# A change to a kernel

A Trainium2 kernel in raw Bass. Each change is traced through the code before it is run; then its result is given, and at the end why.

## The inputs

From the reference program:

~~~python
kernel_name = 'mk_sandwich_d2_jaxref_r8_8a5b8b'
~~~

The reference program's inputs, by name, type and shape:

~~~text
L0_attn_x: float32 [2, 512, 512]
L0_attn_Win: float32 [64, 512]
L0_attn_bin: float32 [64]
L0_attn_ln1_w: float32 [4, 64]
L0_attn_ln1_b: float32 [4, 64]
L0_attn_phz_re: float32 [4, 64]
L0_attn_phz_im: float32 [4, 64]
L0_attn_lc_re: float32 [4, 64]
L0_attn_lc_im: float32 [4, 64]
L0_attn_sc_lin: float32 [4, 64]
L0_attn_ln2_w: float32 [4, 64]
L0_attn_ln2_b: float32 [4, 64]
L0_attn_W1: float32 [4, 256, 64]
L0_attn_b1: float32 [4, 256]
L0_attn_W2: float32 [4, 64, 256]
L0_attn_b2: float32 [4, 64]
L0_attn_lnl_w: float32 [64]
L0_attn_lnl_b: float32 [64]
L0_attn_Wout: float32 [512, 64]
L0_attn_bout: float32 [512]
L0_ffn_packed_weight: int32 [512, 256]
L0_ffn_block_scales: float32 [512, 32]
L0_ffn_global_scale: float32 [1]
L0_ffn_lora_A: float32 [16, 512]
L0_ffn_lora_B: float32 [512, 16]
L1_attn_in_proj_w: float32 [512, 2048]
L1_attn_conv_w: float32 [1024, 4]
L1_attn_conv_b: float32 [1024]
L1_attn_x_proj_w: float32 [64, 1024]
L1_attn_dt_proj_w: float32 [1024, 32]
L1_attn_dt_bias: float32 [1024]
L1_attn_A_log: float32 [1024, 16]
L1_attn_D_param: float32 [1024]
L1_attn_out_proj_w: float32 [512, 1024]
L1_attn_dt_ln_w: float32 [32]
L1_attn_B_ln_w: float32 [16]
L1_attn_C_ln_w: float32 [16]
L1_ffn_w1: float32 [1792, 512]
L1_ffn_w1_scale: float32 [14, 4]
L1_ffn_w3: float32 [1792, 512]
L1_ffn_w3_scale: float32 [14, 4]
L1_ffn_w2: float32 [512, 1792]
L1_ffn_w2_scale: float32 [4, 14]
~~~

## The kernel

This version passes the check below. Parts that the changes do not touch are left out, as marked.

~~~python
from contextlib import ExitStack
import concourse.bass as bass
from concourse import mybir
F32 = mybir.dt.float32
I32 = mybir.dt.int32
ALU = mybir.AluOpType
ACT = mybir.ActivationFunctionType
AX_X = mybir.AxisListType.X
P = 128
W = 512
TOK = 1024
SEQ = 512
CH = 256
NCHUNK = TOK // CH
TB = CH // P
KT = W // P
DEPTH, DIM, DFF = 4, 64, 256
DIN, NS, RK = 1024, 16, 32
CT = DIN // P
HCT = CT // 2
INTER = 1792
NJ = INTER // P
SLOTS = 3
UNITS = 2 * NS
DRING = 4
BRING = 3
FINE, COARSE = 32, 16
CST = {}
# ... lines 29 to 35 left out
NCST = _at
WP = {}
# ... lines 38 to 40 left out
    _at += _n
NWP = _at
NLW = DIN
AT = {
    0: ["Q.h11", "Q.w10", "R.attn_out", "F.last_hide", "Q.g12"],
    1: ["R.a_norm", "F.last_act", "Q.w11", "Q.h12", "P.z0"],
    2: ["F.last_ffn", "R.x1", "P.gate0", "Q.g13", "P.z1"],
    3: ["F.last_cen1", "R.xn", "F.last_var1", "P.gate1", "Q.w12", "Q.h13", "P.z2"],
    4: ["P.gate2", "Q.w13", "P.z3", "R.turn_xn", "Q.y_done"],
    5: ["P.gate3", "P.turn_y0"],
    6: ["Q.y_stats", "P.turn_y1", "R.ffn0", "Q.result"],
    7: ["R.ffn1"],
    8: ["R.f_stats", "P.out0"],
    9: ["R.x2", "P.out1"],
    10: ["R.x2n", "P.out2"],
    11: ["P.out3", "R.turn_x2"],
    12: ["P.o_stats", "R.in0"],
    13: ["P.x3", "R.in1"],
    14: ["P.x3n", "R.conv0", "R.in2"],
    15: ["P.turn_x3", "R.conv1", "R.in3"],
    16: ["R.conv2", "P.g0"],
    17: ["P.h0", "R.conv3", "P.g1"],
    18: ["P.w0", "P.h1", "R.x_proj"],
    19: ["P.w1", "R.ms", "P.g2"],
    20: ["P.h2", "R.norm_bc", "P.g3"],
    21: ["P.w2", "P.h3", "R.turn_bc", "P.g4"],
    22: ["P.w3", "P.h4", "R.dt0"],
    23: ["P.w4", "P.g5", "R.dt1"],
    24: ["P.h5", "P.g6", "R.dt_log"],
    25: ["P.w5", "P.h6", "R.skip0", "P.g7"],
    26: ["P.w6", "P.h7", "R.skip1", "R.dtx", "P.g8"],
    27: ["P.w7", "P.h8"],
    28: ["P.w8", "P.g9"],
    29: ["P.h9", "P.g10"],
    30: ["P.w9", "P.h10"],
    31: ["P.g11"],
}
def pieces(k, u):
    for name in AT[u]:
        who, what = name.split(".")
        c = k + {"R": 1, "P": -1, "Q": -2, "F": 1}[who]
        if 0 <= c < NCHUNK and (who != "F" or c == 0):
            yield what, c
ROUND0 = [("cen2", "Y"), ("cen1", "X"), ("var2", "Y"), ("var1", "X"), ("sig1", "X"), ("turn", "X"), ("hide", "Y"),
          ("scan", "X"), ("act", "Y"), ("add", "X"), ("ffn", "Y")]
ORDER0 = []
for _r in range(2 * DEPTH + 2):
    for _what, _who in ROUND0:
# ... lines 89 to 96 left out
UNPACK = 32
UNPACK_AT = ("var1", "var2", "sig1", "hide", "act")
LORA_AT = (("sig1", 3, 1), ("hide", 3, 0), ("scan", 3, 1), ("act", 3, 0))
RSTD_OF = {"a_norm": ("r1", 0), "x1": ("r2", 1), "f_stats": ("r3", 2), "x2": ("r4", 3),
           "o_stats": ("p5", 4), "x3": ("p6", 5), "y_stats": ("p7", 6)}
def parts(what):
    name = what.rstrip("0123456789")
    return name, int(what[len(name):] or 0)
SEGS = [(0, RK), (RK, RK + NS), (RK + NS, RK + 2 * NS)]
ROUNDS = range(-1, NCHUNK + 2)
def build(nc, a, out):
    ctx = ExitStack()
    with ctx:
        def sb(name, shape, dt=F32):
            return ctx.enter_context(nc.sbuf_tensor(name, shape, dt))
        def sem(name):
            return ctx.enter_context(nc.semaphore(name))
        PS = ctx.enter_context(nc.psum_tensor("PS", [P, 8, 512], F32))
        TR = (0, 1)
        MMB = (2, 3)
        GUB = (4, 5)
        YAB = (6, 7)
# ... lines 119 to 123 left out
        XR = sb("XR", [P, TOK // P, W])
        HT = sb("HT", [P, 2, KT, CH])
        XF = sb("XF", [P, KT, CH])
        LR = sb("LR", [P, TB, W])
        LP = sb("LP", [P, TB, W])
# ... lines 129 to 131 left out
        DT = sb("DT", [P, 2, CT, CH])
        DTX = sb("DTX", [P, 2, CT, CH])
        XI = sb("XI", [P, CT, CH + 4])
        XC = sb("XC", [P, CT, CH])
        TH = sb("TH", [P, 2, CH])
        Y = sb("Y", [P, 2, TB, DIN])
        BB = sb("BB", [P, 2, 2, CH])
        DA = sb("DA", [P, DRING, HCT, CH])
        DBX = sb("DBX", [P, BRING, HCT, CH])
        H = sb("H", [P, 2, HCT, CH])
        HC = sb("HC", [P, UNITS, HCT])
        G = sb("G", [P, 2, W])
        GT = sb("GT", [P, 2, CH])
        HJ = sb("HJ", [P, 2, CH])
        SP = sb("SP", [P, TB, 64])
        SPN = sb("SPN", [P, 2, TB, 64])
        DR = sb("DR", [48, CH])
        HN = sb("HN", [P, SEQ])
        BS = sb("BS", [P, 8, TB, 6])
        MV = sb("MV", [P, 8, TB, 2])
        VE = sb("VE", [P, 8, TB])
        RS = sb("RS", [P, 8, TB])
        MS = sb("MS", [P, 3, TB])
        MSR = sb("MSR", [P, 3, TB])
        half = sb("half", [P, 8])
        NA = sb("NA", [P, P])
# ... lines 158 to 161 left out
        COS = Y[:, 0, :, :].rearrange("p a (b t) -> p (a b) t", t=SEQ)
        SIN = Y[:, 1, :, :].rearrange("p a (b t) -> p (a b) t", t=SEQ)
# ... lines 164 to 169 left out
        UR, VI, HB = (wk2[:, i, :] for i in range(3))
        xi4 = XI[:, :, :].rearrange("p c t -> p (c t)")
# ... lines 172 to 177 left out
        FR = sb("FR", [P, DEPTH, FINE + 1])
        FI = sb("FI", [P, DEPTH, FINE + 1])
        CR = sb("CR", [P, DEPTH, COARSE + 1])
        CI = sb("CI", [P, DEPTH, COARSE + 1])
        tt4 = [xi4[:, i * 512:(i + 1) * 512] for i in range(4)]
        pz = sb("pz", [P, 16, DEPTH])
        b1n = sb("b1n", [P, 8])
        def C(name, i=None):
            lo, hi = CST[name]
            return cst[:, lo:hi] if i is None else cst[:, lo + i:lo + i + 1]
# ... lines 188 to 201 left out
        wsc = nc.dram_tensor("w_scaled", (NJ, P, 1536), F32, kind="Internal").ap()
        b_rows = nc.dram_tensor("b_rows", (NCHUNK, NS, CH), F32, kind="Internal").ap()
# ... lines 204 to 223 left out
        readers = [("xt0_copied", i + 1) for i in range(8)]
        readers += [("weff_ready", i + 1) for i in range(4)]
        for k in ROUNDS:
            for n in range(UNITS):
                for what, c in pieces(k, n):
# ... lines 229 to 236 left out
                        readers += [("yt", 4 * c + 2 * i + h + 1) for h in range(2)]
                    elif name == "ffn":
                        readers.append(("ffn0_copied", TB * c + i + 1))
                    elif name == "out" and i % 2 == 0:
                        readers.append(("out_copied", TB * c + i // 2 + 1))
                    elif what == "turn_x2":
                        readers += [("ht", TB * c + tb + 1) for tb in range(TB)]
                    elif what == "turn_x3":
# ... lines 245 to 256 left out
        def bank(name, value):
            return PS[:, MMB[mm_index[(name, value)] % 2], :]
        stream, last_use = [], {}
        for k in ROUNDS:
            for n in range(UNITS):
                for what, c in pieces(k, n):
                    name, i = parts(what)
                    uses = {"z": [("ip", c, 2 + i // 2)], "in": [("ip", c, i // 2)], "g": [("w", c, i)],
                            "w": [("w", c, i)], "out": [("op", c, 0), ("op", c, 1)] if i == 0 else [("op", c, i % 2)]
                            }.get(name, [])
                    for it in uses:
                        if it not in last_use:
# ... lines 269 to 271 left out
        def loaded(kind, c, i):
            q = item[(kind, c, i)]
            return q % SLOTS, s[f"ld{q % SLOTS}"], 16 * (q // SLOTS + 1)
        def freed(kind, c, i):
            q = item[(kind, c, i)]
            return s[f"free{q % SLOTS}"], q // SLOTS + 1
        def in_done(c, m):
            return freed("ip", c, m // 2) if m % 2 else (s["in_prod"], 2 * c + m // 2 + 1)
        def z_done(c, i):
            return freed("ip", c, 2 + i // 2) if i % 2 else (s["z_prod"], 2 * c + i // 2 + 1)
        def out_done(c, tb):
            return freed("op", c, 1) if tb else (s["out_prod"], c + 1)
        NB = [PS[:, h, 0:CH] for h in range(2)]
        VB = [PS[:, h, CH:2 * CH] for h in range(2)]
        HID = [PS[:, 4 + 2 * h:6 + 2 * h, :].rearrange("p b (f t) -> p b f t", f=2) for h in range(2)]
        def half_cols(h):
            return slice(h * CH, (h + 1) * CH)
        block = ctx.enter_context(nc.Block())
        @block.sync
        def _(sp):
# ... lines 292 to 319 left out
            def fetch(q):
                kind, c, i = stream[q]
                if q >= SLOTS:
                    sp.wait_ge(*freed(*stream[q - SLOTS]))
                dst = ring[:, q % SLOTS, :]
                src = {"ip": a["ip"], "op": a["op"], "w": wsc}[kind][i]
                if kind == "w":
                    dst = dst[:, 0:1536]
                sp.dma_start(dst, src).then_inc(s[f"ld{q % SLOTS}"], 16)
            def spread_b(c, m):
                g = 8 * c + m
                if m == 0:
                    sp.wait_ge(s["b_stored"], 16 * (c + 1))
                if g >= 2:
                    sp.wait_ge(s["dbx"], 4 * (g - 1))
                sp.dma_start(BB[:, g % 2, :, :], b_rows[c, 2 * m:2 * m + 2, :][None, :, :].to_broadcast((P, 2, CH))
                             ).then_inc(s[f"bb{g % 2}"], 16)
# ... lines 337 to 340 left out
            for k in ROUNDS:
                for u in range(UNITS):
                    if 0 <= k < NCHUNK and u % 4 == 0 and u // 4 + 2 < NS // 2:
                        spread_b(k, u // 4 + 2)
                    for what, c in pieces(k, u):
                        if what == "turn_bc":
                            sp.wait_ge(s["dr"], c + 1)
                            sp.dma_start(b_rows[c], DR[RK:RK + NS, :]).then_inc(s["b_stored"], 16)
                        if what == "g11" or (what == "dtx" and c == 0):
                            n = c + 2 if what == "g11" else 0
                            if n < NCHUNK:
                                spread_b(n, 0)
                                spread_b(n, 1)
                        if what == "dtx" and c == 1:
                            spread_b(1, 0)
                            spread_b(1, 1)
                    while q < len(stream) and last_use[stream[q - SLOTS]] <= (k, u):
                        fetch(q)
                        q += 1
                    for what, c in pieces(k, u):
                        if what == "result":
                            sp.wait_ge(s["result"], TB * (c + 1))
                            sp.dma_start(out.rearrange("(n p) v -> p n v", p=P)[:, TB * c:TB * c + TB, :],
                                         XR[:, TB * c:TB * c + TB, :]).then_inc(s["stored_out"], 16)
            while q < len(stream):
                fetch(q)
                q += 1
            sp.wait_ge(s["stored_out"], 16 * NCHUNK)
        @block.tensor
        def _(pe):
            def turn(dst, src, srcs=4):
                for i in range(srcs):
                    last = pe.transpose(dst[:, i * P:(i + 1) * P], src(i), ident)
                return last
            def free(name, value):
                i = mm_index[(name, value)]
                if i >= 2:
                    pe.wait_ge(s[readers[i - 2][0]], readers[i - 2][1])
# ... lines 379 to 424 left out
            def scan_turn(g):
                pe.wait_ge(s["states"], g + 1)
                for tb in range(TB):
                    if g >= 1:
                        pe.wait_ge(s["y_sum"], 2 * (g - 1) + tb + 1)
                    turn(PS[:, TR[tb], :], lambda i: H[:, g % 2, i, tb * P:(tb + 1) * P]
                         ).then_inc(s["turned_h"], 1)
            for k in ROUNDS:
                for u in range(UNITS):
                    if 0 <= k < NCHUNK:
                        scan_turn(UNITS * k + u)
                    for what, c in pieces(k, u):
# ... lines 437 to 530 left out
                        elif name == "turn_y":
                            for h in range(2):
                                r = 4 * c + 2 * i + h + 1
                                pe.wait_ge(s["gated"], 4 * c + 2 * h + i + 1)
                                free("yt", r)
                                turn(bank("yt", r), lambda e: Y[:, c % 2, i, h * 512 + e * P:h * 512 + (e + 1) * P]
                                     ).then_inc(s["turned_y"], 1)
                        elif name == "out":
                            tb, h = i // 2, i % 2
                            if h == 0:
                                free("out_copied", TB * c + tb + 1)
                            slot, ld, v = loaded("op", c, h)
# ... lines 543 to 583 left out
        def _(act):
            step = [0]
            def link(ins):
                step[0] += 1
                ins.then_inc(s["act_step"], 1)
                act.wait_ge(s["act_step"], step[0])
# ... lines 590 to 634 left out
            def decays(g):
                k, u = g // UNITS, g % UNITS
                n, h = u // 2, u % 2
                if u == 0:
                    act.wait_ge(s["dt_ready"], k + 1)
                    if k == 0:
                        act.wait_ge(s["na_exp"], 1)
                if g >= DRING:
                    act.wait_ge(s["states"], g - DRING + 1)
                for i in range(HCT):
                    ct = HCT * h + i
                    last = act.activation(DA[:, g % DRING, i, :], DT[:, k % 2, ct, :], ACT.Exp,
                                          scale=NA[:, ct * NS + n:ct * NS + n + 1])
                last.then_inc(s["decay"], 1)
            for k in ROUNDS:
                for u in range(UNITS):
# ... lines 651 to 656 left out
                    for what, c in pieces(k, u):
# ... lines 658 to 703 left out
                        elif what in ("dt0", "dt1"):
# ... lines 705 to 708 left out
                            for m in (2 * i, 2 * i + 1):
                                act.wait_ge(s["dt_prod"], 4 * c + m + 1)
                                src = bank("dt_split", 4 * c + m + 1)
                                for e in range(2):
# ... lines 713 to 715 left out
                                    last = act.activation(DT[:, c % 2, ct, :], src[:, e * CH:(e + 1) * CH],
                                                          ACT.Relu, bias=C("dt_bias", ct))
                                last.then_inc(s["dt_split"], 1)
                        elif what == "dt_log":
                            act.wait_ge(s["dt_split"], 4 * (c + 1))
                            link(act.activation(XI[:, :, 3:3 + CH], XI[:, :, 3:3 + CH], ACT.Exp, scale=-1.0))
                            act.activation(XI[:, :, 3:3 + CH], XI[:, :, 3:3 + CH], ACT.Ln, bias=1.0
                                           ).then_inc(s["dt_log"], 1)
                        elif name == "skip":
                            for h in range(2):
                                r = 4 * c + 2 * i + h + 1
# ... lines 727 to 731 left out
                        elif name == "z":
                            r = 4 * c + i + 1
                            act.wait_ge(*z_done(c, i))
                            if r > 2:
                                act.wait_ge(s["gated"], r - 2)
                            act.activation(G[:, r % 2, :], bank("z_read", r), ACT.Tanh, scale=0.5
                                           ).then_inc(s["z_tanh"], 1)
                        elif name == "turn_y":
                            for h in range(2):
                                r = 4 * c + 2 * i + h + 1
                                act.wait_ge(s["turned_y"], r)
                                if r == 4 * c + 1:
                                    d = min(c + 1, NCHUNK - 1)
                                    act.wait_ge(s["skip_prod"], 4 * (d + 1))
                                    act.wait_ge(s["dtx"], d + 1)
                                act.activation(XC[:, HCT * h:HCT * h + HCT, i * P:(i + 1) * P],
                                               bank("yt", r).rearrange("p (k t) -> p k t", k=HCT),
                                               ACT.Copy).then_inc(s["yt"], 1)
                        elif name == "out" and i % 2:
                            tb = i // 2
                            act.wait_ge(*out_done(c, tb))
                            if c and tb == 0:
                                act.wait_ge(s["result"], TB * c)
                            if c == 0 and tb == 0:
                                act.wait_ge(s["weff_ready"], 4)
                            act.activation(LP[:, tb, :], bank("out_copied", TB * c + tb + 1), ACT.Copy
                                           ).then_inc(s["out_copied"], 1)
                        elif what == "turn_x3":
                            for tb in range(TB):
                                act.wait_ge(s["turned_x3"], TB * c + tb + 1)
                                if c and tb == 0:
                                    act.wait_ge(s["gu_prod"], NJ * c)
                                act.activation(XF[:, :, tb * P:(tb + 1) * P],
                                               bank("xf", TB * c + tb + 1).rearrange("p (k t) -> p k t", k=KT),
                                               ACT.Copy).then_inc(s["xf"], 1)
                        elif name == "g":
                            g = NJ * c + i
# ... lines 769 to 772 left out
                                           ).then_inc(s["gate_tanh"], 1)
                        elif what == "y_done":
                            act.wait_ge(*freed("w", c, NJ - 1))
                            act.wait_ge(s["turned_x3"], TB * (c + 1))
                            for tb in range(TB):
                                act.activation(LP[:, tb, :], PS[:, YAB[tb], :], ACT.Copy).then_inc(s["y_copied"], 1)
        @block.gpsimd
        def _(pool):
            step = [0]
            def link(ins):
                step[0] += 1
                ins.then_inc(s["pool_step"], 1)
                pool.wait_ge(s["pool_step"], step[0])
            link(pool.memset(half[:, :], -0.5))
            pool.memset(cv[:, :, :], 0.0)
            link(pool.memset(HC[:, :, :], 0.0))
            pool.wait_ge(s["cst_in"], 16)
            def rstd(st, v, dst, src, n, done):
                pool.wait_ge(s[st], v)
                pool.tensor_tensor(dst, src, half[:, 0:n], ALU.pow).then_inc(s[done], 1)
# ... lines 793 to 812 left out
            last.then_inc(s["diag_ready"], 1)
            pool.wait_ge(s["misc_in"], 48)
            for j in range(NJ):
                pool.wait_ge(s[f"pw{j % SLOTS}"], 16 * (j // SLOTS + 1))
                w = ring[:, j % SLOTS, 0:1536].rearrange("p (q m) -> p q m", q=12)
                pool.tensor_tensor(w, w, scb[:, 12 * j:12 * j + 12][:, :, None].to_broadcast((P, 12, P)), ALU.mult
                                   ).then_inc(s["scaled"], 1)
            def inputs(g):
                k, u = g // UNITS, g % UNITS
                n, h = u // 2, u % 2
                pair = 8 * k + n // 2
                if u == 0:
                    pool.wait_ge(s["dtx"], k + 1)
                if u % 4 == 0:
                    pool.wait_ge(s[f"bb{pair % 2}"], 16 * (pair // 2 + 1))
                if g >= BRING:
                    pool.wait_ge(s["states"], g - BRING + 1)
                pool.tensor_tensor(DBX[:, g % BRING, :, :], DTX[:, k % 2, HCT * h:HCT * h + HCT, :],
                                   BB[:, pair % 2, n % 2, :][:, None, :].to_broadcast((P, HCT, CH)), ALU.mult
                                   ).then_inc(s["dbx"], 1)
            def keep(g):
                pool.wait_ge(s["states"], g + 1)
                pool.tensor_copy(HC[:, g % UNITS, :], H[:, g % 2, :, CH - 1]).then_inc(s["state_kept"], 1)
            for k in ROUNDS:
                for u in range(UNITS):
# ... lines 838 to 844 left out
                    for what, c in pieces(k, u):
                        if what in RSTD_OF:
                            kind, i = RSTD_OF[what]
                            rstd(kind + "_stats", c + 1, RS[:, i, :], VE[:, i, :], TB, kind + "_rstd")
                        elif what == "in0":
                            if c:
                                pool.wait_ge(s["dt_ready"], c)
                            pool.tensor_scalar(XI[:, :, 0:3], cv[:, :, :], 0.0 if c % 2 == 0 else 1.0, None, ALU.mult
                                               ).then_inc(s["carry"], 1)
                        elif what == "x_proj":
                            pool.wait_ge(s["conv"], 4 * (c + 1))
                            pool.tensor_copy(cv[:, :, :], XI[:, :, CH:CH + 3]).then_inc(s["tail_kept"], 1)
                        elif what == "ms":
                            rstd("ms", c + 1, MSR[:, :, :].rearrange("p a b -> p (a b)"),
                                 MS[:, :, :].rearrange("p a b -> p (a b)"), 3 * TB, "ms_rstd")
        @block.vector
        def _(dve):
            step = [0]
            def mark(ins):
                step[0] += 1
                ins.then_inc(s["dve_step"], 1)
            def settle():
                dve.wait_ge(s["dve_step"], step[0])
            def link(ins):
                mark(ins)
                settle()
            def tt(o, x, y, op):
                return dve.tensor_tensor(o, x, y, op)
            def ts(o, x, s1, s2, op0, op1=None):
                return dve.tensor_scalar(o, x, s1, s2, op0) if op1 is None else dve.tensor_scalar(o, x, s1, s2, op0, op1)
            def stt(o, x, sc, y, op0, op1):
                return dve.scalar_tensor_tensor(o, x, sc, y, op0, op1)
            def stats(src, i, eps, done):
                for tb in range(TB):
                    mark(dve.bn_stats(BS[:, i, tb, :], src(tb)))
                settle()
                for tb in range(TB):
                    mark(dve.bn_aggr(MV[:, i, tb, :], BS[:, i, tb, :]))
                settle()
                ts(VE[:, i, :], MV[:, i, :, 1], eps, None, ALU.add).then_inc(s[done], 1)
            def normalise(dst, src, i, tb):
                return ts(dst, src, MV[:, i, tb, 0:1], RS[:, i, tb:tb + 1], ALU.subtract, ALU.mult)
# ... lines 887 to 934 left out
            def powers(R, I, top):
                m = 1
                while m < top:
                    bc = (P, DEPTH, m)
                    cmul((R[:, :, m + 1:2 * m + 1], I[:, :, m + 1:2 * m + 1]),
                         (R[:, :, 1:m + 1], I[:, :, 1:m + 1]),
                         (R[:, :, m:m + 1].to_broadcast(bc), I[:, :, m:m + 1].to_broadcast(bc)), (DEPTH, m))
                    m *= 2
# ... lines 943 to 1049 left out
            def scan(g):
                k, u = g // UNITS, g % UNITS
                dve.wait_ge(s["decay"], g + 1)
                dve.wait_ge(s["dbx"], g + 1)
                if g >= 2:
                    dve.wait_ge(s["turned_h"], 2 * (g - 1))
                    dve.wait_ge(s["state_kept"], g - 1)
                for i in range(HCT):
                    first = HC[:, u, i:i + 1] if k % 2 else 0.0
                    last = dve.tensor_tensor_scan(H[:, g % 2, i, :], DA[:, g % DRING, i, :], DBX[:, g % BRING, i, :],
                                                  first, ALU.mult, ALU.add)
                last.then_inc(s["states"], 1)
            def add_y(g):
                k, u = g // UNITS, g % UNITS
                n, h = u // 2, u % 2
                if u == 0:
                    dve.wait_ge(s["skip_copied"], 4 * (k + 1))
                for tb in range(TB):
                    dve.wait_ge(s["turned_h"], 2 * g + tb + 1)
                    if u >= 2:
                        dve.wait_ge(s["y_sum"], 2 * (g - 2) + tb + 1)
                    y = Y[:, k % 2, tb, 512 * h:512 * h + 512]
                    cn = SPN[:, k % 2, tb, 48 + n:49 + n]
                    stt(y, PS[:, TR[tb], :], cn, y, ALU.mult, ALU.add).then_inc(s["y_sum"], 1)
            def norm_and_add(src, i, c, stat):
                for tb in range(TB):
                    mark(normalise(src[:, tb, :], src[:, tb, :], i, tb))
                settle()
                for tb in range(TB):
                    x = XR[:, TB * c + tb, :]
                    mark(tt(x, x, src[:, tb, :], ALU.add))
                settle()
                stats(lambda tb: XR[:, TB * c + tb, :], i + 1, 1e-5, stat)
            for k in ROUNDS:
                for u in range(UNITS):
# ... lines 1085 to 1090 left out
                    for what, c in pieces(k, u):
# ... lines 1092 to 1145 left out
                        elif what == "ms":
# ... lines 1147 to 1152 left out
                            link(ts(MS[:, 0, :], MS[:, 0, :], 1.0 / RK, 1e-6, ALU.mult, ALU.add))
                            ts(MS[:, 1:3, :], MS[:, 1:3, :], 1.0 / NS, 1e-6, ALU.mult, ALU.add).then_inc(s["ms"], 1)
                        elif what == "norm_bc":
                            dve.wait_ge(s["ms_rstd"], c + 1)
                            for e, (lo, hi) in enumerate(SEGS):
                                for tb in range(TB):
                                    stt(SPN[:, c % 2, tb, lo:hi], SP[:, tb, lo:hi], MSR[:, e, tb:tb + 1],
                                        rmsb[:, lo:hi], ALU.mult, ALU.mult).then_inc(s["spn"], 1)
                        elif what == "dtx":
                            dve.wait_ge(s["dt_log"], c + 1)
                            tt(DT[:, c % 2, :, :], DT[:, c % 2, :, :], XI[:, :, 3:3 + CH], ALU.add
                               ).then_inc(s["dt_ready"], 1)
                            dve.wait_ge(s["dt_ready"], c + 1)
                            tt(DTX[:, c % 2, :, :], DT[:, c % 2, :, :], XC[:, :, :], ALU.mult).then_inc(s["dtx"], 1)
                        elif name == "gate":
                            h, tb = i // 2, i % 2
                            r = 4 * c + i + 1
                            dve.wait_ge(s["z_tanh"], r)
                            stt(G[:, r % 2, :], G[:, r % 2, :], 1.0, bank("z_read", r), ALU.add, ALU.mult
                                ).then_inc(s["z_read"], 1)
                            dve.wait_ge(s["z_read"], r)
                            if i == 0:
                                dve.wait_ge(s["y_sum"], 2 * UNITS * (c + 1))
                            y = Y[:, c % 2, tb, 512 * h:512 * h + 512]
                            stt(y, G[:, r % 2, :], 0.5, y, ALU.mult, ALU.mult).then_inc(s["gated"], 1)
                        elif what == "o_stats":
                            dve.wait_ge(s["out_copied"], TB * (c + 1))
                            stats(lambda tb: LP[:, tb, :], 4, 1e-5, "p5_stats")
                        elif what == "x3":
                            dve.wait_ge(s["p5_rstd"], c + 1)
                            norm_and_add(LP, 4, c, "p6_stats")
                        elif what == "x3n":
                            dve.wait_ge(s["p6_rstd"], c + 1)
                            for tb in range(TB):
                                normalise(LP[:, tb, :], XR[:, TB * c + tb, :], 5, tb).then_inc(s["x3n"], 1)
                        elif name == "h":
                            g = NJ * c + i
# ... lines 1190 to 1192 left out
                            if g >= 2:
                                dve.wait_ge(*freed("w", (g - 2) // NJ, (g - 2) % NJ))
                            stt(HJ[:, g % 2, :], GT[:, g % 2, :], 0.5, PS[:, GUB[g % 2], CH:2 * CH],
                                ALU.mult, ALU.mult).then_inc(s["hj"], 1)
                        elif what == "y_stats":
                            dve.wait_ge(s["y_copied"], TB * (c + 1))
                            stats(lambda tb: LP[:, tb, :], 6, 1e-5, "p7_stats")
                        elif what == "result":
                            dve.wait_ge(s["p7_rstd"], c + 1)
                            for tb in range(TB):
                                mark(normalise(LP[:, tb, :], LP[:, tb, :], 6, tb))
                            settle()
                            for tb in range(TB):
                                x = XR[:, TB * c + tb, :]
                                tt(x, x, LP[:, tb, :], ALU.add).then_inc(s["result"], 1)
def kernel(**inputs):
    import numpy as np
    import concourse.bacc as bacc
    from concourse.bass_utils import run_bass_kernel_spmd
    v = {n: np.ascontiguousarray(np.asarray(x)) for n, x in inputs.items()}
    A0, F0, A1, F1 = "L0_attn_", "L0_ffn_", "L1_attn_", "L1_ffn_"
    def twice(m):
        m = m.reshape(-1, DIM).T
        return np.concatenate([m, m])
    def tiles(m):
        return m.reshape(CT, P, -1).transpose(1, 0, 2).reshape(P, -1)
    one = np.zeros((P, P), np.float32)
    one[:DIM, :DIM] = one[DIM:, DIM:] = 1.0 / DIM
    eye = np.eye(P, dtype=np.float32)
    c = {"ident": eye, "cen": eye - one, "avg": one, "eps": np.full((P, 1), 1e-5, np.float32),
         "bin": twice(v[A0 + "bin"]), "b1": v[A0 + "b1"].reshape(DEPTH * 2, P).T,
         "lnl_w": twice(v[A0 + "lnl_w"]), "lnl_b": twice(v[A0 + "lnl_b"]), "scl": twice(v[A0 + "sc_lin"]),
         "dt_bias": tiles(v[A1 + "dt_bias"]), "D": tiles(v[A1 + "D_param"]), "conv_b": tiles(v[A1 + "conv_b"]),
         "conv_w": tiles(v[A1 + "conv_w"]), "A_log": tiles(v[A1 + "A_log"])}
    for n in ("ln1_w", "ln1_b", "ln2_w", "ln2_b", "b2", "phz_re", "phz_im", "lc_re", "lc_im"):
        c[n] = twice(v[A0 + n])
    cst = np.concatenate([c[n].reshape(P, -1) for n in CST], axis=1)
    assert cst.shape == (P, NCST)
    w1 = v[A0 + "W1"].transpose(2, 0, 1).reshape(DIM, -1)
    w2 = v[A0 + "W2"].reshape(DEPTH, DIM, 2, P).transpose(3, 0, 2, 1).reshape(P, -1)
    wo = v[A0 + "Wout"].T
    win = v[A0 + "Win"].T.reshape(KT, P, DIM).transpose(1, 0, 2).reshape(P, -1)
    wp = np.concatenate([np.concatenate([wo, wo]), tiles(v[A1 + "x_proj_w"].T)], axis=1)
    assert wp.shape == (P, NWP)
    la = v[F0 + "lora_A"].reshape(16, 2, P, 2).transpose(0, 1, 3, 2).reshape(16, 4 * P)
    lw = v[A1 + "dt_proj_w"].T
    packed = v[F0 + "packed_weight"].astype(np.int32).T.reshape(2, P, W)
    ipw = v[A1 + "in_proj_w"].reshape(KT, P, 4, 512).transpose(2, 1, 0, 3).reshape(4, P, 2048)
    opw = v[A1 + "out_proj_w"].T.reshape(2, HCT, P, W).transpose(0, 2, 1, 3).reshape(2, P, 2048)
    g = v[F1 + "w1"].T.reshape(KT, P, NJ, P).transpose(2, 1, 0, 3).reshape(NJ, P, 512)
    u = v[F1 + "w3"].T.reshape(KT, P, NJ, P).transpose(2, 1, 0, 3).reshape(NJ, P, 512)
    d = v[F1 + "w2"].T.reshape(NJ, P, W)
    wq = np.concatenate([g, u, d], axis=2)
    sc = np.concatenate([v[F1 + "w1_scale"], v[F1 + "w3_scale"], v[F1 + "w2_scale"].T], axis=1).reshape(-1)
    arrays = {"cst": cst, "x": v[A0 + "x"].reshape(TOK, W), "wp": wp, "w1": np.concatenate([w1, w1]), "w2": w2,
              "win": win, "lw": lw, "la": la, "lb": v[F0 + "lora_B"].T, "packed": packed,
              "bs": v[F0 + "block_scales"].T, "gs": v[F0 + "global_scale"], "sc": sc, "bout": v[A0 + "bout"],
              "rms": np.concatenate([v[A1 + "dt_ln_w"], v[A1 + "B_ln_w"], v[A1 + "C_ln_w"]]),
              "ip": ipw, "op": opw, "wq": wq}
    arrays = {n: np.ascontiguousarray(x) for n, x in arrays.items()}
    nc = bacc.Bacc("TRN2", target_bir_lowering=False, num_devices=1)
    aps = {n: nc.dram_tensor(f"in_{n}", x.shape, mybir.dt.from_np(x.dtype), kind="ExternalInput").ap()
           for n, x in arrays.items()}
    out = nc.dram_tensor("out_0", (TOK, W), F32, kind="ExternalOutput").ap()
    build(nc, aps, out)
    r = run_bass_kernel_spmd(nc, [{f"in_{n}": x for n, x in arrays.items()}], core_ids=[0])
    return r.results[0]["out_0"].reshape(2, SEQ, W)
~~~

## The check

Each version is built for the chip and then run in the instruction-level simulator with its race detector on. The run must end, and the outputs must be finite and agree with the reference within bounds. A version can fail by a data race, a semaphore race, a deadlock, NaN or inf, wrong values, a read of memory that it has not written, or a refusal by the build. The simulator fills memory that was never written with NaN and refuses most reads of bytes that still belong to an earlier tile.

## Change 1, to the kernel above

~~~diff
--- before.py
+++ after.py
@@ -41,46 +41,44 @@
     _at += _n
 NWP = _at
 NLW = DIN
-AT = {
-    0: ["Q.h11", "Q.w10", "R.attn_out", "F.last_hide", "Q.g12"],
-    1: ["R.a_norm", "F.last_act", "Q.w11", "Q.h12", "P.z0"],
-    2: ["F.last_ffn", "R.x1", "P.gate0", "Q.g13", "P.z1"],
-    3: ["F.last_cen1", "R.xn", "F.last_var1", "P.gate1", "Q.w12", "Q.h13", "P.z2"],
-    4: ["P.gate2", "Q.w13", "P.z3", "R.turn_xn", "Q.y_done"],
-    5: ["P.gate3", "P.turn_y0"],
-    6: ["Q.y_stats", "P.turn_y1", "R.ffn0", "Q.result"],
-    7: ["R.ffn1"],
-    8: ["R.f_stats", "P.out0"],
-    9: ["R.x2", "P.out1"],
-    10: ["R.x2n", "P.out2"],
-    11: ["P.out3", "R.turn_x2"],
-    12: ["P.o_stats", "R.in0"],
-    13: ["P.x3", "R.in1"],
-    14: ["P.x3n", "R.conv0", "R.in2"],
-    15: ["P.turn_x3", "R.conv1", "R.in3"],
-    16: ["R.conv2", "P.g0"],
-    17: ["P.h0", "R.conv3", "P.g1"],
-    18: ["P.w0", "P.h1", "R.x_proj"],
-    19: ["P.w1", "R.ms", "P.g2"],
-    20: ["P.h2", "R.norm_bc", "P.g3"],
-    21: ["P.w2", "P.h3", "R.turn_bc", "P.g4"],
-    22: ["P.w3", "P.h4", "R.dt0"],
-    23: ["P.w4", "P.g5", "R.dt1"],
-    24: ["P.h5", "P.g6", "R.dt_log"],
-    25: ["P.w5", "P.h6", "R.skip0", "P.g7"],
-    26: ["P.w6", "P.h7", "R.skip1", "R.dtx", "P.g8"],
-    27: ["P.w7", "P.h8"],
-    28: ["P.w8", "P.g9"],
-    29: ["P.h9", "P.g10"],
-    30: ["P.w9", "P.h10"],
-    31: ["P.g11"],
-}
+BEFORE = {
+    "attn_out": 1.5, "a_norm": 2, "x1": 3, "xn": 4, "turn_xn": 6.4, "ffn0": 7.5, "ffn1": 8,
+    "f_stats": 9, "x2": 10, "x2n": 11, "turn_x2": 12,
+    "in0": 13.5, "in1": 14.5, "in2": 15.6, "in3": 17.5,
+    "conv0": 15.5, "conv1": 17, "conv2": 18.5, "conv3": 20.5, "x_proj": 21.5, "ms": 22.2, "norm_bc": 23.2,
+    "turn_bc": 24.5, "dt0": 25.5, "log0": 25.6, "dt1": 26.5, "dtx0": 27, "log1": 27.1, "skip0": 27.5, "dtx1": 28.2,
+    "skip1": 28.5}
+AFTER = {
+    "z0": 0.5, "silu0": 1, "gate0": 1.1, "z1": 2.5, "silu1": 3.1, "gate1": 3.2, "z2": 4.5, "silu2": 5, "gate2": 5.1,
+    "z3": 5.5, "silu3": 7, "gate3": 7.1, "turn_y0": 8.5, "turn_y1": 9.5,
+    "out0": 10.5, "out1": 11.5, "out2": 12.5, "out3": 13.4,
+    "o_stats": 14, "x3": 15, "x3n": 16, "turn_x3": 17.1}
+FIRST_G, PER_BLOCK = 18, 2
+TIMES = {}
+for _c in range(NCHUNK):
+    for _what, _t in BEFORE.items():
+        TIMES[_what, _c] = UNITS * (_c - 1) + _t
+    for _what, _t in AFTER.items():
+        TIMES[_what, _c] = UNITS * (_c + 1) + _t
+    if _c == NCHUNK - 1:
+        for _i in range(4):
+            TIMES[f"z{_i}", _c] = UNITS * _c + 14.5 + _i
+            TIMES[f"silu{_i}", _c] = UNITS * _c + 14.6 + _i
+    _per = 1 if _c >= NCHUNK - 2 else PER_BLOCK
+    for _i in range(NJ):
+        _t = UNITS * (_c + 1) + FIRST_G + _per * _i
+        TIMES[f"g{_i}", _c] = _t + 0.7
+        TIMES[f"h{_i}", _c] = _t + 1 + 0.3
+        TIMES[f"w{_i}", _c] = _t + _per + 0.8
+    TIMES["y_done", _c] = _t + _per + 0.9
+    TIMES["y_stats", _c] = _t + _per + 1
+    TIMES["result", _c] = _t + _per + 2
+for _what, _t in (("hide", 1.6), ("act", 2.1), ("ffn", 2.5), ("cen1", 3.1), ("var1", 4.1)):
+    TIMES["last_" + _what, 0] = -UNITS + _t
+ROUNDS = range(-1, NCHUNK + 2)
 def pieces(k, u):
-    for name in AT[u]:
-        who, what = name.split(".")
-        c = k + {"R": 1, "P": -1, "Q": -2, "F": 1}[who]
-        if 0 <= c < NCHUNK and (who != "F" or c == 0):
-            yield what, c
+    now = UNITS * k + u
+    return [key for key, t in sorted(TIMES.items(), key=lambda e: e[1]) if now <= t < now + 1]
 ROUND0 = [("cen2", "Y"), ("cen1", "X"), ("var2", "Y"), ("var1", "X"), ("sig1", "X"), ("turn", "X"), ("hide", "Y"),
           ("scan", "X"), ("act", "Y"), ("add", "X"), ("ffn", "Y")]
 ORDER0 = []
@@ -103,7 +101,6 @@
     name = what.rstrip("0123456789")
     return name, int(what[len(name):] or 0)
 SEGS = [(0, RK), (RK, RK + NS), (RK + NS, RK + 2 * NS)]
-ROUNDS = range(-1, NCHUNK + 2)
 def build(nc, a, out):
     ctx = ExitStack()
     with ctx:
@@ -179,6 +176,7 @@
         FI = sb("FI", [P, DEPTH, FINE + 1])
         CR = sb("CR", [P, DEPTH, COARSE + 1])
         CI = sb("CI", [P, DEPTH, COARSE + 1])
+        gate_last = xi4[:, 0:2048].rearrange("p (i w) -> p i w", i=4)
         tt4 = [xi4[:, i * 512:(i + 1) * 512] for i in range(4)]
         pz = sb("pz", [P, 16, DEPTH])
         b1n = sb("b1n", [P, 8])
@@ -275,6 +273,8 @@
         def freed(kind, c, i):
             q = item[(kind, c, i)]
             return s[f"free{q % SLOTS}"], q // SLOTS + 1
+        def gate_of(c, i):
+            return gate_last[:, i, :] if c == NCHUNK - 1 else G[:, i % 2, :]
         def in_done(c, m):
             return freed("ip", c, m // 2) if m % 2 else (s["in_prod"], 2 * c + m // 2 + 1)
         def z_done(c, i):
@@ -346,14 +346,9 @@
                         if what == "turn_bc":
                             sp.wait_ge(s["dr"], c + 1)
                             sp.dma_start(b_rows[c], DR[RK:RK + NS, :]).then_inc(s["b_stored"], 16)
-                        if what == "g11" or (what == "dtx" and c == 0):
-                            n = c + 2 if what == "g11" else 0
-                            if n < NCHUNK:
-                                spread_b(n, 0)
-                                spread_b(n, 1)
-                        if what == "dtx" and c == 1:
-                            spread_b(1, 0)
-                            spread_b(1, 1)
+                    if u == UNITS - 1 and 0 <= k + 1 < NCHUNK:
+                        spread_b(k + 1, 0)
+                        spread_b(k + 1, 1)
                     while q < len(stream) and last_use[stream[q - SLOTS]] <= (k, u):
                         fetch(q)
                         q += 1
@@ -635,8 +630,9 @@
             def decays(g):
                 k, u = g // UNITS, g % UNITS
                 n, h = u // 2, u % 2
+                if u < 2:
+                    act.wait_ge(s["dt_ready"], 2 * k + u + 1)
                 if u == 0:
-                    act.wait_ge(s["dt_ready"], k + 1)
                     if k == 0:
                         act.wait_ge(s["na_exp"], 1)
                 if g >= DRING:
@@ -716,11 +712,11 @@
                                     last = act.activation(DT[:, c % 2, ct, :], src[:, e * CH:(e + 1) * CH],
                                                           ACT.Relu, bias=C("dt_bias", ct))
                                 last.then_inc(s["dt_split"], 1)
-                        elif what == "dt_log":
-                            act.wait_ge(s["dt_split"], 4 * (c + 1))
-                            link(act.activation(XI[:, :, 3:3 + CH], XI[:, :, 3:3 + CH], ACT.Exp, scale=-1.0))
-                            act.activation(XI[:, :, 3:3 + CH], XI[:, :, 3:3 + CH], ACT.Ln, bias=1.0
-                                           ).then_inc(s["dt_log"], 1)
+                        elif name == "log":
+                            xi = XI[:, HCT * i:HCT * (i + 1), 3:3 + CH]
+                            act.wait_ge(s["dt_split"], 4 * c + 2 * (i + 1))
+                            link(act.activation(xi, xi, ACT.Exp, scale=-1.0))
+                            act.activation(xi, xi, ACT.Ln, bias=1.0).then_inc(s["dt_log"], 1)
                         elif name == "skip":
                             for h in range(2):
                                 r = 4 * c + 2 * i + h + 1
@@ -732,9 +728,15 @@
                         elif name == "z":
                             r = 4 * c + i + 1
                             act.wait_ge(*z_done(c, i))
-                            if r > 2:
+                            if c == NCHUNK - 1:
+                                act.wait_ge(s["dt_ready"], 2 * (c + 1))
+                            elif i < 2 and c >= 1:
                                 act.wait_ge(s["gated"], r - 2)
-                            act.activation(G[:, r % 2, :], bank("z_read", r), ACT.Tanh, scale=0.5
+                                if c >= 2:
+                                    act.wait_ge(s["result"], TB * (c - 1))
+                            elif r > 2:
+                                act.wait_ge(s["gated"], r - 2)
+                            act.activation(gate_of(c, i), bank("z_read", r), ACT.Tanh, scale=0.5
                                            ).then_inc(s["z_tanh"], 1)
                         elif name == "turn_y":
                             for h in range(2):
@@ -743,7 +745,7 @@
                                 if r == 4 * c + 1:
                                     d = min(c + 1, NCHUNK - 1)
                                     act.wait_ge(s["skip_prod"], 4 * (d + 1))
-                                    act.wait_ge(s["dtx"], d + 1)
+                                    act.wait_ge(s["dtx"], 2 * (d + 1))
                                 act.activation(XC[:, HCT * h:HCT * h + HCT, i * P:(i + 1) * P],
                                                bank("yt", r).rearrange("p (k t) -> p k t", k=HCT),
                                                ACT.Copy).then_inc(s["yt"], 1)
@@ -751,7 +753,7 @@
                             tb = i // 2
                             act.wait_ge(*out_done(c, tb))
                             if c and tb == 0:
-                                act.wait_ge(s["result"], TB * c)
+                                act.wait_ge(s["turned_x3"], TB * c)
                             if c == 0 and tb == 0:
                                 act.wait_ge(s["weff_ready"], 4)
                             act.activation(LP[:, tb, :], bank("out_copied", TB * c + tb + 1), ACT.Copy
@@ -773,9 +775,9 @@
                                            ).then_inc(s["gate_tanh"], 1)
                         elif what == "y_done":
                             act.wait_ge(*freed("w", c, NJ - 1))
-                            act.wait_ge(s["turned_x3"], TB * (c + 1))
-                            for tb in range(TB):
-                                act.activation(LP[:, tb, :], PS[:, YAB[tb], :], ACT.Copy).then_inc(s["y_copied"], 1)
+                            act.wait_ge(s["gated"], 4 * min(c + 2, NCHUNK))
+                            for tb in range(TB):
+                                act.activation(G[:, tb, :], PS[:, YAB[tb], :], ACT.Copy).then_inc(s["y_copied"], 1)
         @block.gpsimd
         def _(pool):
             step = [0]
@@ -821,8 +823,8 @@
                 k, u = g // UNITS, g % UNITS
                 n, h = u // 2, u % 2
                 pair = 8 * k + n // 2
-                if u == 0:
-                    pool.wait_ge(s["dtx"], k + 1)
+                if u < 2:
+                    pool.wait_ge(s["dtx"], 2 * k + u + 1)
                 if u % 4 == 0:
                     pool.wait_ge(s[f"bb{pair % 2}"], 16 * (pair // 2 + 1))
                 if g >= BRING:
@@ -848,7 +850,7 @@
                             rstd(kind + "_stats", c + 1, RS[:, i, :], VE[:, i, :], TB, kind + "_rstd")
                         elif what == "in0":
                             if c:
-                                pool.wait_ge(s["dt_ready"], c)
+                                pool.wait_ge(s["dt_ready"], 2 * c)
                             pool.tensor_scalar(XI[:, :, 0:3], cv[:, :, :], 0.0 if c % 2 == 0 else 1.0, None, ALU.mult
                                                ).then_inc(s["carry"], 1)
                         elif what == "x_proj":
@@ -1158,23 +1160,26 @@
                                 for tb in range(TB):
                                     stt(SPN[:, c % 2, tb, lo:hi], SP[:, tb, lo:hi], MSR[:, e, tb:tb + 1],
                                         rmsb[:, lo:hi], ALU.mult, ALU.mult).then_inc(s["spn"], 1)
-                        elif what == "dtx":
-                            dve.wait_ge(s["dt_log"], c + 1)
-                            tt(DT[:, c % 2, :, :], DT[:, c % 2, :, :], XI[:, :, 3:3 + CH], ALU.add
+                        elif name == "dtx":
+                            half_ct = slice(HCT * i, HCT * (i + 1))
+                            dve.wait_ge(s["dt_log"], 2 * c + i + 1)
+                            tt(DT[:, c % 2, half_ct, :], DT[:, c % 2, half_ct, :], XI[:, half_ct, 3:3 + CH], ALU.add
                                ).then_inc(s["dt_ready"], 1)
-                            dve.wait_ge(s["dt_ready"], c + 1)
-                            tt(DTX[:, c % 2, :, :], DT[:, c % 2, :, :], XC[:, :, :], ALU.mult).then_inc(s["dtx"], 1)
+                            dve.wait_ge(s["dt_ready"], 2 * c + i + 1)
+                            tt(DTX[:, c % 2, half_ct, :], DT[:, c % 2, half_ct, :], XC[:, half_ct, :], ALU.mult
+                               ).then_inc(s["dtx"], 1)
+                        elif name == "silu":
+                            r = 4 * c + i + 1
+                            dve.wait_ge(s["z_tanh"], r)
+                            stt(gate_of(c, i), gate_of(c, i), 1.0, bank("z_read", r), ALU.add, ALU.mult
+                                ).then_inc(s["z_read"], 1)
                         elif name == "gate":
                             h, tb = i // 2, i % 2
-                            r = 4 * c + i + 1
-                            dve.wait_ge(s["z_tanh"], r)
-                            stt(G[:, r % 2, :], G[:, r % 2, :], 1.0, bank("z_read", r), ALU.add, ALU.mult
-                                ).then_inc(s["z_read"], 1)
-                            dve.wait_ge(s["z_read"], r)
+                            dve.wait_ge(s["z_read"], 4 * c + i + 1)
                             if i == 0:
                                 dve.wait_ge(s["y_sum"], 2 * UNITS * (c + 1))
                             y = Y[:, c % 2, tb, 512 * h:512 * h + 512]
-                            stt(y, G[:, r % 2, :], 0.5, y, ALU.mult, ALU.mult).then_inc(s["gated"], 1)
+                            stt(y, gate_of(c, i), 0.5, y, ALU.mult, ALU.mult).then_inc(s["gated"], 1)
                         elif what == "o_stats":
                             dve.wait_ge(s["out_copied"], TB * (c + 1))
                             stats(lambda tb: LP[:, tb, :], 4, 1e-5, "p5_stats")
@@ -1196,15 +1201,15 @@
                                 ALU.mult, ALU.mult).then_inc(s["hj"], 1)
                         elif what == "y_stats":
                             dve.wait_ge(s["y_copied"], TB * (c + 1))
-                            stats(lambda tb: LP[:, tb, :], 6, 1e-5, "p7_stats")
+                            stats(lambda tb: G[:, tb, :], 6, 1e-5, "p7_stats")
                         elif what == "result":
                             dve.wait_ge(s["p7_rstd"], c + 1)
                             for tb in range(TB):
-                                mark(normalise(LP[:, tb, :], LP[:, tb, :], 6, tb))
+                                mark(normalise(G[:, tb, :], G[:, tb, :], 6, tb))
                             settle()
                             for tb in range(TB):
                                 x = XR[:, TB * c + tb, :]
-                                tt(x, x, LP[:, tb, :], ALU.add).then_inc(s["result"], 1)
+                                tt(x, x, G[:, tb, :], ALU.add).then_inc(s["result"], 1)
 def kernel(**inputs):
     import numpy as np
     import concourse.bacc as bacc
~~~

### Trace

1. The diff, in order.
 - `AT` becomes `TIMES`, built from `BEFORE`, `AFTER` and the feed-forward times; `pieces(k, u)` sorts the keys that fall in one unit. This sets program order on every engine. `ROUNDS` moves up.
 - `gate_last`: a [P, 4, 512] view of `XI`. `gate_of` selects it for chunk 3, otherwise `G[:, i % 2, :]`.
 - SP: `spread_b(k + 1, 0)` and `spread_b(k + 1, 1)` move to unit 31 (`BB`, `bb0`, `bb1`).
 - ACT `decays`, Pool `inputs`, Pool `in0`, ACT `turn_y`: thresholds for `dt_ready` and `dtx` go to two per chunk.
 - ACT `log`: halves of `XI`; `dt_log` two per chunk.
 - ACT `z`: new waits, destination `gate_of`.
 - ACT `out`: its wait becomes `turned_x3`, guarding `LP`.
 - ACT `y_done`: waits on `gated`, writes `G`.
 - DVE: `dtx` by halves, `silu` split from `gate`, `y_stats` and `result` on `G`.

2. The schedule, with UNITS = 32, NCHUNK = 4, NJ = 14. `_per` is 2 for chunks 0 and 1, and 1 for chunks 2 and 3.
 - Chunk 0: last `_t` = 32+18+26 = 76; `w13` 78.8, `y_done` 78.9, `y_stats` 79, `result` 80.
 - Chunk 1: `y_done` 110.9, `y_stats` 111, `result` 112.
 - Chunk 2: last `_t` = 96+18+13 = 127; `w13` 128.8, `y_done` 128.9, `y_stats` 129, `result` 130.
 - Chunk 3: `y_done` 160.9, `y_stats` 161, `result` 162.
 `range(-1, 6)` covers times -32 to 191, so nothing drops out.

3. Does the `gate_last` view fit, and is `XI` free by then? `XI` holds 8 × 260 = 2080 elements per partition and the view takes 2048. Chunk 3's first `z` is at 96+14.5 = 110.5 and waits `dt_ready` >= 8. The eighth increment is chunk 3's `dtx1` add, the last printed reader of the second `XI` half; the first half's add comes before it on DVE, and its increment is counted too. The chunk 3 convolutions precede that chain through `conv` and `x_proj`. Closed by `act.wait_ge(s["dt_ready"], 2 * (c + 1))`.

4. Can the half-size `dtx` counts cross? Chunk c's half i waits `dt_log` >= 2c+i+1. ACT issues log0 at 25.6 and log1 at 27.1, while `dtx0` is at 27 and `dtx1` at 28.2. Each `log` waits `dt_split` >= 4c+2 or 4c+4; `dt0` makes two increments and `dt1` two more. `decays` at u=0 waits 2k+1 and at u=1 waits 2k+2, matching h = 0 and h = 1. Pool `inputs` does likewise with `dtx`. The DVE read of the newly added `DT` half waits for `dt_ready`, as the Trainium skill requires for a same-engine read after write on VectorE. These counts agree.

5. Is `spread_b` at unit 31 still ordered? For k=0 it loads chunk 1: m=0 gives g=8, waiting `b_stored` >= 32 and `dbx` >= 28; m=1 waits `dbx` >= 32. Those are the round's 28 and 32 input products, so each `BB` slot has been consumed. `turn_bc` at 24.5 issued the store earlier on SP. For k=-1, m=0 and 1 have g<2 and only the store matters. Closed.

6. Does `LP` remain safe without its `result` wait? `result` and `y_stats` now use `G`, so `LP`'s last reader per chunk is the `turn_x3` transpose of the `x3n` output. The wait `turned_x3` >= 2c before chunk c's first copy covers that read; chunk 0 keeps `weff_ready`. Closed.

7. `G` is shared by gates and by `y_done`. Chunk 2's `z0` (r=9) and `z1` (r=10) wait `gated` >= 7 and 8, then `result` >= 2, which is chunk 0's result at 80. Chunk 2's `z2` and `z3` wait `gated` 9 and 10. Chunk 1 has no earlier `result` to respect. Chunk 3 avoids `G`. So overwriting of a normalised `y` by a later gate is closed.

8. Now `y_done`, which writes `G` after
 `act.wait_ge(s["gated"], 4 * min(c + 2, NCHUNK))`.
 - c=0: needs 8, that is chunk 1's gates; its `gate3` is at 64+7.1 = 71.1, before `y_stats` at 79 on DVE. Met.
 - c=1: needs 12, chunk 2's `gate3` at 96+7.1 = 103.1, before 111. Met.
 - c=2: needs 4 × min(4, 4) = 16, chunk 3's `gate3` at 128+7.1 = 135.1.
 - c=3: needs 16 again, long past by 160.9.

9. Can c=2's wait be satisfied? Could ACT simply sit at 128.9 while DVE goes on to 135.1? DVE's program for k=4, u=1 lists `y_stats` of chunk 2 at 129, then `gate0` of chunk 3 at 129.1. The DVE line is `dve.wait_ge(s["y_copied"], TB * (c + 1))`, i.e. `y_copied` >= 6. Only `y_done` increments `y_copied`, two per chunk: chunks 0 and 1 leave it at 4. The remaining two come after ACT's wait for `gated` >= 16.

10. Does `gated` have any other source? The only printed increment is DVE's `gate` branch, one per gate. With chunks 0 to 2 complete it stands at 12. Chunk 3's four gates sit at 129.1, 131.2, 133.1 (`gate2` at 5.1) and 135.1, all behind `y_stats` in DVE's queue. A wait on DVE's own queue holds the instructions that follow, and the Trainium skill gives VectorE strict FIFO order. ACT waits for DVE's `gate3`; DVE waits for ACT's copies. No schedule breaks this circle, since both thresholds are fixed.

11. Is step 9's order exact? `sorted` uses 127+1+1 = 129 and 128+1.1 = 129.1, and both fall in unit 129. Step 10's `gate2` time is 128+5.1 = 133.1, so it too is later. The order stands.

12. Is something certain met sooner? `silu` and `gate` hand over through `z_read`, with r increasing 13 to 16 for chunk 3. The bank order (`mm_index`) and the PE code for `z` are partly left out, so those lines cannot be judged. Nothing printed gives an earlier fault.

13. Forecast: the run proceeds through round 3, then ACT stops in `y_done` of chunk 2 with `gated` at 12 of 16, and DVE stops in `y_stats` of chunk 2 with `y_copied` at 4 of 6. This holds on every schedule, ranking above any unseen bank race. A deadlock is expected.

Verdict before the run: it deadlocks (chance of passing: 3 in 100).

### Result

The version deadlocked.

~~~text
DeadlockException: Deadlock detected!
simulate(): machine quiescent with 10 timeline(s) still parked — deadlock:
  Core 0: PE waits for SP, SP waits for PE.
  Core 0: PE is stuck at I-2206 (EventSemaphore, just before kernel.py:564): ld2 (Sem159) is 128 and must be >= 144. SP I-226 (DMACopy, kernel.py:328) would add 16, but SP is stuck at it; 17 more instructions would add to it.
  Core 0: SP is stuck at I-226 (DMACopy, kernel.py:328): free2 (Sem162) is 7 and must be >= 8. PE I-2217 (Matmult, kernel.py:575) would add 1, but comes 10 instructions after I-2206, where PE is stuck; 18 more instructions would add to it.
  Core 0: DVE is stuck at I-8216 (TensorScalarPtr, kernel.py:878): gate_tanh (Sem227) is 12 and must be >= 13. ACT I-4703 (Activation, kernel.py:774) would add 1, but comes 1 instruction after I-4702, where ACT is stuck; 43 more instructions would add to it.
  Core 0: ACT is stuck at I-4702 (EventSemaphore, just before kernel.py:774): gu_prod (Sem226) is 12 and must be >= 13. PE I-2214 (Matmult, kernel.py:564) would add 1, but comes 8 instructions after I-2206, where PE is stuck; 43 more instructions would add to it.
  Core 0: PL is stuck at I-5723 (TensorCopy, kernel.py:837): states (
~~~

## Trying a fix

PE waits for `ld2` >= 144, stream item 26; SP, at that fetch, waits for `free2` >= 8, item 23. Counting first uses in `TIMES` makes item 23 chunk 0's `w11`, items 24 and 25 chunk 1's two `op` blocks at 74.5, and item 26 the block for `g12` at 74.7. Piece `w11`, which frees item 23, comes at 74.8, behind `g12` on PE. ACT, at 12 of 13, and DVE follow; the rest is cut off. The new `w` offset of 0.8 against 0.7 for `g` holds two feed-forward slots beside the two `op` slots. A repair must free block i before block i+1 is needed, everywhere; 0.6 does. The `y_done` circle of steps 8 to 10 is separate: chunk 3's gates never use `G`, so its cap becomes `NCHUNK - 1`.

~~~diff
--- before.py
+++ after.py
@@ -70,5 +70,5 @@
         TIMES[f"g{_i}", _c] = _t + 0.7
         TIMES[f"h{_i}", _c] = _t + 1 + 0.3
-        TIMES[f"w{_i}", _c] = _t + _per + 0.8
+        TIMES[f"w{_i}", _c] = _t + _per + 0.6
     TIMES["y_done", _c] = _t + _per + 0.9
     TIMES["y_stats", _c] = _t + _per + 1
@@ -776,5 +776,5 @@
                         elif what == "y_done":
                             act.wait_ge(*freed("w", c, NJ - 1))
-                            act.wait_ge(s["gated"], 4 * min(c + 2, NCHUNK))
+                            act.wait_ge(s["gated"], 4 * min(c + 2, NCHUNK - 1))
                             for tb in range(TB):
                                 act.activation(G[:, tb, :], PS[:, YAB[tb], :], ACT.Copy).then_inc(s["y_copied"], 1)
~~~

`w11` at 74.6 frees item 23 before `g12`; `g13` takes item 24's slot after `out2`, and chunk 2's outputs against chunk 1's blocks repeat the pattern at 106.5. Each `h` at 1.3 still precedes its `w`. `y_done` of chunk 2 then needs 12 gates, met by 103.1, and all uses of `G` by gates are counted. The risks are same-unit fetches behind `spread_b` and waits in left-out lines. A pass is likely. Chance of passing: 82 in 100.

The patched version passed the check.

The run confirms the two hunks together; neither was run alone, and the patched version was not run on a chip. It cures both circles and keeps the change, giving up only that PE can issue `g` i+1 before it waits for `h` i. "A repair must free block i before block i+1 is needed" is too strong: with the second `op` half first listed at `out1`, `g12` would take the slot freed by `w10` (72.8), and by the printed times that clears this point too (not run). The item count rests on left-out lines that append to `stream`.

## Why change 1 failed

The rule comes from the code: `fetch(q)` waits for the last use of item q - `SLOTS`, and PE runs its pieces in order, so item q may be needed only after that use. Before the change `AT` protected these lines: it put the outs in units 8 to 11, after `Q.w13` (4) and before `P.g0` (16). A chip would hang too (not run).

The second circle has its own rule: a wait may count only increments that its own successors do not hold back, and `y_done` counted gates queued behind `y_stats`.

The trace in hindsight. Right verdict, wrong cause. Step 12 is false: "Nothing printed gives an earlier fault"; the ring stops at `g12` of chunk 0, time 74.7. Step 13 is false: "ACT stops in `y_done` of chunk 2 with `gated` at 12 of 16"; ACT stops on `gu_prod`, and DVE on `gate_tanh`, not on `y_copied` at 4 of 6. Its "the run proceeds through round 3" is false as well, since time 74.7 lies in round 2. No step traced `stream`, `fetch` and `freed`.

The circle in steps 8 to 10 is real by the printed lines (`y_stats` 129, `gate0` 129.1) but was not reached, as the ring stops first. The patched version lacks it: `min(c + 2, NCHUNK - 1)` needs 12. Step 3 leaned partly on left-out convolution lines.

To carry over. When a change reorders work that shares an in-order slot ring, list the items by first use and check that item q is first needed only after the last use of item q - SLOTS, down to the order inside one unit.
